# A change to a kernel

A Trainium2 kernel in raw Bass. Each change is traced through the code before it is run; then its result is given, and at the end why.

## The inputs

From the reference program:

~~~python
kernel_name = 'mk_macaron_d2_jaxref_r8_f82ae6'
~~~

The reference program's inputs, by name, type and shape:

~~~text
L0_attn_x: float32 [8, 512, 128]
L0_attn_q_w1: float32 [128, 128]
L0_attn_q_b1: float32 [128]
L0_attn_q_w2: float32 [128, 128]
L0_attn_q_b2: float32 [128]
L0_attn_k_w1: float32 [128, 128]
L0_attn_k_b1: float32 [128]
L0_attn_k_w2: float32 [128, 128]
L0_attn_k_b2: float32 [128]
L0_attn_v_w: float32 [128, 128]
L0_attn_v_b: float32 [128]
L0_attn_g_w: float32 [128, 128]
L0_attn_g_b: float32 [128]
L0_attn_p_w: float32 [128, 128]
L0_attn_p_b: float32 [128]
L0_ffn_gate_w: float32 [128, 24]
L0_ffn_gate_b: float32 [24]
L0_ffn_w1: float32 [24, 128, 512]
L0_ffn_b1: float32 [24, 512]
L0_ffn_w2: float32 [24, 512, 128]
L0_ffn_b2: float32 [24, 128]
L1_attn_wq: float32 [128, 128]
L1_attn_wk: float32 [128, 128]
L1_attn_wv: float32 [128, 128]
L1_ffn_router_w: float32 [128, 8]
L1_ffn_router_b: float32 [8]
L1_ffn_sw1: float32 [128, 256]
L1_ffn_sb1: float32 [256]
L1_ffn_sw2: float32 [256, 128]
L1_ffn_sb2: float32 [128]
L1_ffn_rw1: float32 [8, 128, 256]
L1_ffn_rb1: float32 [8, 256]
L1_ffn_rw2: float32 [8, 256, 128]
L1_ffn_rb2: float32 [8, 128]
~~~

## The kernel

This version passes the check below. Parts that the changes do not touch are left out, as marked.

~~~python
from collections import defaultdict, namedtuple
from contextlib import ExitStack
import concourse.bass as bass
import numpy as np
from concourse import mybir
F32 = mybir.dt.float32
F16 = mybir.dt.float16
I32 = mybir.dt.int32
ALU = mybir.AluOpType
ACT = mybir.ActivationFunctionType
AX = mybir.AxisListType
SYNC, TENSOR = mybir.EngineType.SP, mybir.EngineType.PE
P = 128
D = 128
BATCHES, SEQ = 8, 512
STREAMS = 2
SB = BATCHES // STREAMS
BT = SEQ // P
# ... lines 19 to 31 left out
LOW_ROW = 32
BIAS_ROWS = 2 * LOW_ROW
class Layer:
    def __init__(self, name, experts, hidden, teams):
        self.name, self.E, self.H, self.teams = name, experts, hidden, teams
# ... lines 37 to 51 left out
L0 = Layer("l0", 24, 512, 1)
L1 = Layer("l1", 8, 256, 2)
MAX_TILES = max(l.tiles * l.teams for l in (L0, L1))
assert L1.tiles <= L0.tiles and L0.teams == 1
LAYER = [L0, L0, L1, L1]
# ... lines 57 to 69 left out
    at, out = 0, {}
# ... lines 71 to 74 left out
WCOL, WCOLS = columns([(m, D) for m in MATS] + [
    ("sw1", L1.H), ("sw2", L1.chunks * D), ("q_b1", 1), ("k_b1", 1), ("v_b", 1), ("g_b", 1), ("sb1", L1.chunks)])
BCOL, BCOLS = columns([("b2_0", D), ("b2_1", D), ("q_b2", D), ("k_b2", D), ("p_b", D), ("sb2", D),
                       ("w1_last0", L0.H), ("w1_last1", L1.H)])
BIAS_KEPT = BCOL["w1_last0"][0]
BIAS_PIECES = [(lo, min(lo + SEQ, end)) for start, end in ((0, BIAS_KEPT), (BIAS_KEPT, BCOLS)) for lo in range(start, end, SEQ)]
CCOL, CCOLS = columns([("ident", P), ("rev0", L0.E), ("rev1", L1.E), ("iota", 1), ("one", 1),
                       ("gate_w0", L0.E), ("gate_w1", L1.E), ("gate_b0", L0.E), ("gate_b1", L1.E),
                       ("heads", D), ("causal", P), ("cos", SEQ), ("sin", SEQ)])
TABLES = CCOL["heads"][0]
HCOL, HCOLS = columns([("before", P), ("ones", P)] + [(f"carry{p}", LAYER[p].E * (part_tiles(p) + 1)) for p in range(ROUNDS)] + [("select", L0.E * P), ("select_cut", L0.E * P)])
HALF_KEPT = HCOL["select"][0]
LATE_SETS, LATE_ROWS = 4, 1
Ev = namedtuple("Ev", "kind s p i")
PE, SC, VE, GP, SY, DMA = "TensorE", "ScalarE", "VectorE", "GpSimd", "SyncE", "DMA"
# ... lines 90 to 96 stand in the diff
ZERO_PACE = 6.0
ZERO_PARTS = [[(0, range(L0.groups))] + [(n, range(L1.groups)) for n in range(1, L1.teams)],
              [(0, range(g, g + 2)) for g in range(0, L0.groups, 2)] + [(n, range(L1.groups)) for n in range(1, L1.teams)]]
def norm_lead(norm):
    return norm._replace(i=norm.i - norm.i % 2) if norm.p == 0 else norm
def norm_end(lead):
    return lead._replace(i=lead.i + 1) if lead.p == 0 else lead
def zeroed_groups(ev):
    return ZERO_PARTS[ev.s][ev.i]
SCORE_BANKS = 3
SCORE_TILES = [(0, 1, 3 * P), (2, 1, 0), (1, 2, 0), (3, 0, 0)]
W1_PARTS = [Ev("w1_0", 0, 0, e) for e in range(L0.E)] + [Ev("w1_1", 0, 0, u) for u in range(L1.E // L1.unit)]
# ... lines 109 to 113 left out
         "ca_flip": (SCORE_BANKS, SC), "ca_out": (1, VE)}
def copied(kib):
    return [(SY, 0.45, 0.0), (DMA, kib / 250, 2.0)]
def work(ev):
    layer = LAYER[min(ev.p, ROUNDS - 1)]
    tokens = part_tiles(min(ev.p, ROUNDS - 1))
    n = layer.E * tokens / 1000
    more = ev.kind == "r_slot" and not first_part(ev.p, ev.i)
    unit = layer.unit
    fixed = {
        "load_x": [copied(210)], "load_const": [copied(90)], "load_tables": [copied(500)], "load_weights": [copied(880)],
        "load_half": [copied(200)], "load_select": [copied(600)],
# ... lines 126 to 132 stand in the diff
        "shared1": [[(PE, 1.85, 0.2), (SC, 1.3, 0.15)]], "shared2": [[(PE, 2.1, 0.2), (VE, 0.7, 0.1)]],
        "r_soft": [[(VE, 0.6, 0.1), (SC, 1.6, 0.1)]], "r_norm": [[(VE, 0.7, 0.1)]],
        "r_top": [[(VE, 1.0 + 5 * n, 0.1)]], "r_gap": [[(VE, 0.2, 0.1), (SC, 1.6, 0.1)]],
        "r_rank": [[(VE, 0.6 + 3 * n, 0.1), (PE, 0.3 + n, 0.2)]], "r_slot": [[(VE, 3.4 + 9 * n if more else 2.2 + 5 * n, 0.1)]],
        "r_page": [[(VE, 1.5, 0.1)]],
        "r_share": [[(VE, 0.8, 0.1)]], "r_end": [[(VE, 0.5, 0.1), (PE, 0.1, 0.2)]], "r_send": [[(VE, 0.3, 0.1)]],
        "scatter": [[(GP, 1.27 * TOP_K * tokens, 2.2)]], "gather": [[(GP, 1.27 * TOP_K * BT, 2.4)]], "add": [[(VE, 2.4, 0.1)]],
        "regs": [[(PE, 0.1, 0.7)], [(SY, 1.2, 0.1)]],
        "bring": [[(SY, 0.45 * unit + 0.08, 0.0), (DMA, 0.9, 2.0)]],
        "fetch": [[(SY, 1.3, 0.0), (DMA, 1.1, 2.0)]],
        "l1": [[(PE, 0.75, 0.22), (SC, 0.62, 0.16)]], "l2": [[(PE, 1.04 if unit == 1 else 1.09, 0.22)]], "ystore": [[(SC, 0.55, 0.15)] + copied(256)],
        "la_qk": [[(PE, 1.85, 0.2), (SC, 1.3, 0.15)]], "la_vg": [[(PE, 1.85, 0.2), (SC, 1.3, 0.15)]],
# ... lines 145 to 151 left out
        "store": [copied(256)],
# ... lines 153 to 161 left out
        self.at, self.before, self.landings = {}, {}, {None: 0}
# ... lines 163 to 167 left out
        self.at[user], self.before[user] = self.free.pop(0)
# ... lines 169 to 174 left out
class Process:
    def __init__(self, steps, rank, parent=None):
        self.steps, self.rank, self.parent, self.children = steps, rank, parent, 0
# ... lines 178 to 182 left out
class Plan:
    def __init__(self):
        self.lines = {e: Engine() for e in (PE, SC, VE, GP, SY, DMA)}
# ... lines 186 to 193 left out
        for rank, steps in [((-1,), self.prepare())] + [((s,), self.stream(s)) for s in range(STREAMS)]:
            self.spawn(steps, rank)
# ... lines 196 to 201 left out
    def paces(self):
        steps = [(end, ev) for _, end, ev in self.lines[PE].given if ev.kind in TENSOR_STEPS]
        after, n = {}, 0
        for start, end, ev in self.lines[GP].given:
            if ev.kind == "zeros":
                continue
            pairs = BT * len(of_part(ev.p, ev.i)) if ev.kind == "scatter" else BT
            for pair in range(pairs):
                while n < len(steps) and steps[n][0] <= start + (end - start) * pair / pairs - AHEAD:
# ... lines 211 to 216 left out
    def spawn(self, steps, rank, parent=None):
        process = Process(steps, rank, parent)
        self.at(self.now, lambda: self.advance(process))
    def advance(self, process):
# ... lines 221 to 231 left out
        elif isinstance(told, Join):
            process.children = len(told.courses)
            for n, steps in enumerate(told.courses):
                self.spawn(steps, process.rank + (n,), process)
# ... lines 236 to 238 left out
        elif isinstance(told, Take):
            told.pool.asked.append((process.rank, len(told.pool.at), told, process))
# ... lines 241 to 267 left out
    def start(self, run, process):
        chains = work(run.ev)
        left = [len(chains)]
        def next_of(chain):
# ... lines 272 to 282 left out
            self.lines[engine].queue.append((rank_on(engine, run.ev, process.rank), self.count, length, run.ev, ended))
# ... lines 284 to 292 left out
        _, _, length, ev, ended = first
# ... lines 294 to 300 left out
    def stage(self, kind, s, p, i, hooks=None):
        ev, hooks = Ev(kind, s, p, i), dict(hooks or {})
        n, reader = BANKS.get(kind, (0, None))
        users = [(ev, j) for j in range(n)]
        if n:
            yield Take(self.banks, users, 1)
        if reader:
            more = hooks.get(reader)
            def read():
                for user in users:
                    self.give(self.banks, user)
                if more:
                    more()
            hooks[reader] = read
        yield Run(ev, hooks)
    def prepare(self):
        def load(kind, s=0, i=0):
            yield from self.stage(kind, s, 0, i)
            self.mark((kind, s, i))
        def part(n):
            ev = W1_PARTS[n]
            yield Take(self.raw, [ev], 1)
            yield from self.stage(*ev)
            yield Await(["bias"])
            yield from self.stage("split" + ev.kind[2:], 0, 0, ev.i, {PE: lambda: self.give(self.raw, ev)})
# ... lines 326 to 331 stand in the diff
            self.spawn(load("load_x", 0, b), rank)
        for kind in ("load_half", "load_bias", "load_cut"):
            self.spawn(load(kind), rank)
        yield Sleep(4.0)
        parts = [part(n) for n in range(len(W1_PARTS))]
        for n, steps in enumerate(parts):
            self.spawn(steps, (0, 2, n))
            if n == 3:
                yield Sleep(6.0)
                self.spawn(load("zero"), rank)
                yield Sleep(6.5)
        yield Await([("load_bias", 0, 0), ("load_cut", 0, 0)])
        for i in range(2):
            yield from self.stage("bias", 0, 0, i)
        self.mark("bias")
        yield Sleep(20)
        for b in range(SB):
            self.spawn(load("load_x", 1, b), rank)
        self.spawn(self.zeros(), rank)
        yield Await([("split", len(W1_PARTS) // 2)])
        self.spawn(load("load_select"), rank)
# ... lines 353 to 356 left out
        for kind, i in (("load_tables", 0), ("load_weights", 0), ("load_select", 1)):
            yield from load(kind, 0, i)
    def zeros(self):
        for s, i in [(1, i) for i in range(len(ZERO_PARTS[1]))] + [(0, i) for i in range(1, len(ZERO_PARTS[0]))]:
            yield from self.stage("zero", s, 0, i)
            self.mark(("zero", s, i))
# ... lines 363 to 369 left out
    def normed(self, role, s, p, b):
# ... lines 371 to 378 left out
        yield from self.stage(*norm)
# ... lines 380 to 383 left out
        def turning():
            yield from self.stage(*turn, {SC: lambda: self.mark(turn)})
            self.give(self.xn, norm)
            self.mark(("sent", s, p, b, role))
        self.spawn(turning(), (2 * p + s, 0, b))
# ... lines 389 to 396 left out
    def gate(self, s, p, b):
# ... lines 398 to 400 left out
        layer, turn = LAYER[p], Ev("turn_g", s, p, b)
        read = self.readers(2 if layer is L1 else 1, turn)
        def shared():
            yield from self.stage("shared1", s, p, b, read)
            yield from self.stage("shared2", s, p, b, {PE: lambda: self.give(self.sets_for(p), Ev("set", s, p, b))})
            self.mark(("shared", s, p, b))
        if layer is L1:
            self.spawn(shared(), (2 * p + s, 1, b))
        yield from self.stage("score", s, p, b, read)
    def combine(self, s, p, b):
        users = [Ev("got", s, p, 2 * b + pair) for pair in range(2)]
        yield Take(self.got, users, 2 * TOP_K)
        yield from self.stage("gather", s, p, b)
        if p and LAYER[p - 1] is L1:
            yield Await([("shared", s, p - 1, b)])
        yield from self.stage("add", s, p, b)
        for user in users:
            self.give(self.got, user)
    def linear(self, s, p, b):
# ... lines 420 to 422 left out
        def others():
            yield from self.stage("la_vg", s, p, b, read)
# ... lines 425 to 428 left out
        self.spawn(others(), (2 * p + s, 1, b))
        yield from self.stage("la_qk", s, p, b, read)
        yield from self.stage("la_second", s, p, b)
        yield from self.stage("la_soft", s, p, b, {VE: soft})
        yield from self.stage("la_heads", s, p, b)
        yield Await([("la_vg", s, p, b)])
        yield from self.stage("la_mix", s, p, b)
        yield from self.stage("la_moved", s, p, b)
        yield from self.stage("la_out", s, p, b, {PE: lambda: self.give(self.sets, user)})
    def causal(self, s, p, b):
        yield from self.normed("a", s, p, b)
        read = self.readers(3, Ev("turn_a", s, p, b))
        yield Join([self.stage(kind, s, p, b, read) for kind in ("ca_q", "ca_k", "ca_v")])
        for kind in ("ca_score", "ca_flip", "ca_out"):
            yield from self.stage(kind, s, p, b)
    def batch(self, s, p, b):
# ... lines 445 to 448 left out
        if p == ROUNDS:
            yield from self.stage("store", s, p, b)
# ... lines 451 to 463 left out
    def places(self, s, p, q):
        layer, user = LAYER[p], Ev("set", s, p, SB + q)
        turn = lambda kind, hooks=None: self.stage(kind, s, p, q, hooks)
# ... lines 467 to 473 left out
        for k in range(TOP_K):
            yield from self.stage("r_top", s, p, TOP_K * q + k)
# ... lines 476 to 482 left out
        def scatter():
            yield Await([("sent", s, p, b, "g") for b in of_part(p, q)])
            if p == 0:
                yield Await([("zero", s, i) for i, (n, _) in enumerate(ZERO_PARTS[s]) if n == 0])
# ... lines 487 to 489 left out
        self.spawn(scatter(), (2 * p + s, 0, q))
# ... lines 491 to 493 left out
    def route(self, s, p, team):
        layer = LAYER[p]
        turn = lambda kind, hooks=None: self.stage(kind, s, p, team, hooks)
# ... lines 497 to 502 left out
        self.spawn(shares(), (2 * p + s, 2, team))
    def experts(self, s, p, team):
        layer = LAYER[p]
        per_group = BT // layer.unit
        units = range(team * layer.units, (team + 1) * layer.units)
        rank, turn = (2 * p + s, 3, team), Ev("experts", s, p, team)
        left = {g: per_group for g in layer.rows(team)}
        def fetch(g):
            user = Ev("fetch", s, p, g)
            yield Take(self.turned, [user], 1)
            yield from self.stage(*user)
# ... lines 514 to 518 left out
        def bring(unit):
            yield from self.stage("bring", s, p, unit)
            self.mark(Ev("bring", s, p, unit))
        def brings():
            yield Await(["split"])
            for unit in units:
                if unit % (LOAD_GROUPS * per_group) == units[0] % (LOAD_GROUPS * per_group):
                    yield from self.stage("regs", s, p, unit // per_group)
                ev = Ev("bring", s, p, unit)
                yield Take(self.second, [ev], layer.unit)
                self.spawn(bring(unit), rank)
        def second(unit):
            g, bring = unit // per_group, Ev("bring", s, p, unit)
            yield from self.stage("l2", s, p, unit)
# ... lines 533 to 540 left out
            if not left[g]:
                y = Ev("ystore", s, p, g)
                yield Take(self.y, [y], 1)
                yield from self.stage(*y, {SC: lambda: self.give(self.banks, (Ev("out", s, p, g), 0))})
                self.give(self.y, y)
                self.mark(y)
        def first(unit):
# ... lines 548 to 551 left out
            yield from self.stage("l1", s, p, unit, {PE: made})
            self.spawn(second(unit), rank)
        self.spawn(fetches(), rank)
        self.spawn(brings(), rank)
        yield Take(self.tensor, [turn], 1)
        for unit in units:
# ... lines 558 to 562 left out
            self.spawn(first(unit), rank)
# ... lines 564 to 574 left out
    def ranked(self, steps, rank):
        key = ("ranked", self.count, rank)
# ... lines 577 to 580 left out
        self.spawn(course(), rank)
# ... lines 582 to 595 left out
def rank_on(engine, ev, rank):
# ... lines 597 to 599 left out
    if engine == PE:
        return (expert, ev.kind == "l1") + rank
    return (not expert, False) + rank
class Signal:
    def __init__(self, sem, order, raises, s=None):
        self.sem, self.value, self.raises = sem, {}, raises
        total = 0
        for ev in order:
# ... lines 608 to 610 left out
    def after(self, ev, j=None):
        n = self.raises[ev.kind] if j is None else j + 1
        return self, self.value[ev] + n
    def after_all(self, evs):
        return self, max(self.after(ev)[1] for ev in evs)
class Lane:
    def __init__(self, engine):
        self.do, self.passed = engine, {}
    def wait_ge(self, signal, value):
        if self.passed.get(signal, 0) < value:
            self.passed[signal] = value
            self.do.wait_ge(signal.sem, value)
class Landing:
    def __init__(self, sem, pool):
        self.sem, self.pool = sem, pool
    def after(self, user):
        return self, 16 * self.pool.landings[user]
# ... lines 628 to 631 left out
def block_parts(words, hidden):
    v = words.bitcast(F16)
    return v[:, 0:hidden], v[:, hidden:2 * hidden], v[:, 2 * hidden:2 * hidden + P]
def macaron_program(nc, x_in, w_in, bias_in, const_in, half_in, w1_0, w2_0, w1_1, w2_1, x_out):
    with ExitStack() as ctx:
        plan = Plan()
        def sb(name, shape, dt):
            return ctx.enter_context(nc.sbuf_tensor(name, shape, dt))
        def bank(name, shape=(P, SEQ), dt=F32):
            return ctx.enter_context(nc.psum_tensor(name, list(shape), dt))
        def slots(name, n, shape=(SEQ,), dt=F32):
            mem = sb(name, [P, n, *shape], dt)
            return [mem[:, i] for i in range(n)]
        x_res = [sb(f"x_res{s}", [P, NT, D], F32) for s in range(STREAMS)]
# ... lines 646 to 652 stand in the diff
        tile_expert = [sb(f"tile_expert{s}", [1, 2, MAX_TILES], I32) for s in range(STREAMS)]
        xn_mem, xt_mem = slots("xn", 2), slots("xt", 2)
# ... lines 655 to 661 stand in the diff
        xt_mem += [late[:, 6 * LATE_SETS + LATE_ROWS + i] for i in range(LATE_ROWS)]
        rows_sent = sb("rows_sent", [P, STREAMS * SB, SEQ], F32)
        rows_mem = [rows_sent[:, i] for i in range(STREAMS * SB)]
        score_mem = slots("scores", STREAMS, (L0.E * NT,))
        got_mem = slots("got", plan.got.n)
        turned_mem = slots("turned", plan.turned.n)
        second_mem, hid_mem = slots("second", plan.second.n), slots("hid", plan.hid.n)
        y_pair = sb("y", [P, plan.y.n * SEQ], F32)
        y_mem = [y_pair[:, i * SEQ:(i + 1) * SEQ] for i in range(plan.y.n)]
        raw_mem = hid_mem + second_mem
        bias_high_mem = y_pair.bitcast(F16)
        norm_mem = slots("norm", 2, (11 * 2 * BT,))
        route_small = {L0: slots("route_l0", STREAMS, (2, 96)), L1: slots("route_l1", STREAMS * L1.teams, (2, 40))}
        route_wide = slots("route_wide", STREAMS * L1.teams, (4 * L1.E * L1.nt + L1.E,))
# ... lines 676 to 682 stand in the diff
        y_dram = {layer: [[nc.dram_tensor(f"y_{layer.name}{s}_{n}", [layer.tiles * P, D], F32, kind="Internal").ap()
                           for n in range(layer.teams)] for s in range(STREAMS)] for layer in (L0, L1)}
        heads_dram = [nc.dram_tensor(f"heads{i}", [HEADS, D, SEQ // HEADS], F32, kind="Internal").ap() for i in range(BATCHES)]
        def wcol(name):
# ... lines 687 to 692 stand in the diff
            return bias_part(*BCOL[name])
        def ccol(name):
            return const[:, CCOL[name][0]:CCOL[name][1]]
        def hcol(name):
            return half[:, HCOL[name][0]:HCOL[name][1]]
        def block_of(layer, e):
            return block_parts(blocks[layer][:, e * layer.block:(e + 1) * layer.block], layer.H)
        def x_view(ap, s, b):
            return ap[s * SB + b].rearrange("(t p) d -> p t d", p=P)
        def x_of(ev):
            return x_res[ev.s][:, BT * ev.i:BT * ev.i + BT, :]
        def bank_of(ev, j=0):
            return banks[plan.banks.at[ev, j]]
        def set_of(ev, b):
            pool, user = plan.sets_for(ev.p), Ev("set", ev.s, ev.p, b)
            mem, small = (late_set_mem, late_set_small) if pool is plan.late_sets else (set_mem, set_small)
            i = pool.at[user]
            return [mem[i][:, n, :] for n in range(mem[i].shape[1])], small[i]
# ... lines 711 to 714 left out
        def halves(rows):
            return rows.bitcast(F16).rearrange("p (t h d) -> p t h d", t=BT, h=2)
        def raw_of(ev):
            return plan.raw.at[Ev("w1" + ev.kind[5:], *ev[1:])]
        def route_parts(ev, q):
            layer, nt = LAYER[ev.p], part_tiles(ev.p)
            E, n, by_token = layer.E, layer.E * nt, "p (t e) -> p t e"
            if layer is L0:
                mem, _ = set_of(ev, SB + q)
                picks, wide, marks = mem[0:TOP_K], mem[2], mem[3]
            else:
                mem = route_wide[ev.s * layer.teams + q]
                picks, wide, marks = [mem[:, n * k:n * k + n] for k in range(TOP_K)], mem[:, n * TOP_K:], mem[:, n * (TOP_K + 1):]
# ... lines 728 to 730 left out
            mark, total = [marks.bitcast(F16)[:, m * k:m * k + m].rearrange("p (e t) -> p e t", e=E) for k in range(2)]
# ... lines 732 to 736 left out
        def pages_of(ev):
            E, mem = LAYER[ev.p].E, page_mem[ev.s]
            return [mem[:, E * n:E * n + E] for n in range(8)], [mem[:, 8 * E + n:8 * E + n + 1] for n in range(3)]
# ... lines 740 to 748 left out
        def signal(name, engine, s=None, **raises):
            return Signal(ctx.enter_context(nc.semaphore(name)), plan.order[engine], raises, s)
        def signals(name, engine, **raises):
            return [signal(f"{name}{s}", engine, s, **raises) for s in range(STREAMS)]
# ... lines 753 to 758 left out
        const_loaded, tables_loaded, weights_loaded, half_loaded, bias_loaded, cut_loaded = (
            Loaded(n + "_loaded") for n in ("const", "tables", "weights", "half", "bias", "cut"))
# ... lines 761 to 784 left out
        w1_part = signal("w1_part", PE, split_0=1, split_1=1)
        xt_done = signals("xt_done", SC, turn_a=1, turn_g=1)
        rows_high = signals("rows_high", SC, turn_g=1)
        shared_gelu = signals("shared_gelu", SC, shared1=2)
        route_exp = signals("route_exp", SC, r_soft=1)
        gap_exp = signals("gap_exp", SC, r_gap=1)
        attn_gelu = signals("attn_gelu", SC, la_qk=2, la_vg=2)
        attn_exp = signals("attn_exp", SC, la_soft=4, ca_score=len(SCORE_TILES))
        attn_copy = signals("attn_copy", SC, ca_v=1, ca_flip=len(SCORE_TILES))
        w1_high = signal("w1_high", SC, split_0=1, split_1=L1.unit)
        bias_high = signal("bias_high", SC, bias=1)
        hidden_gelu = signals("hidden_gelu", SC, l1=1)
        y_copied = signals("y_copied", SC, ystore=1)
        norm_done = signals("norm_done", VE, norm_a=1, norm_g=1)
# ... lines 799 to 804 stand in the diff
        exp_asked = signals("exp_asked", VE, r_soft=1)
        gap_made = signals("gap_made", VE, r_gap=1)
        counted = signals("counted", VE, r_rank=1)
        rank_read = signals("rank_read", VE, r_slot=1)
        slots_ready = signals("slots_ready", VE, r_slot=1)
        paged = signals("paged", VE, r_page=1)
        experts_counted = signals("experts_counted", VE, r_end=1)
        experts_named = signals("experts_named", VE, r_send=1)
        routed = signals("routed", VE, r_share=1)
        attn_sized = signals("attn_sized", VE, la_second=2)
        soft_done = signals("soft_done", VE, la_soft=2)
        masked = signals("masked", VE, la_heads=1)
        mixed = signals("mixed", VE, la_mix=2)
# ... lines 818 to 823 left out
        zero_made = signal("zero_made", GP, zeros=1)
# ... lines 825 to 903 left out
        def score_parts(mem, i):
            where = [(mem[3][:, 0:P], mem[2][:, 3 * P:4 * P]), (mem[1][:, 0:2 * P], mem[1][:, 2 * P:4 * P]),
                     (mem[2][:, 0:3 * P], mem[3][:, P:4 * P]), (mem[0], mem[5])]
# ... lines 907 to 909 left out
        def tensor_program():
# ... lines 911 to 923 left out
            def cut_last(ev, layer):
# ... lines 925 to 927 left out
                t.wait_ge(cut_loaded, 16)
# ... lines 929 to 931 left out
                for i in range(layer.unit):
                    e, at = ev.i * layer.unit + i, slice(i * layer.H, (i + 1) * layer.H)
                    t.do.matmul(bk[:, at], ccol("ident"), raw[:, at], start=True, stop=False)
                    m = t.do.matmul(bk[:, at], select_cut[:, P * e:P * e + P], last, start=False, stop=True)
# ... lines 936 to 953 left out
            def shared2(ev):
# ... lines 955 to 957 left out
                for at in spans(BT):
                    t.do.matmul(bk[:, at], first_select, bcol("sb2"), start=True, stop=False)
# ... lines 960 to 962 left out
            def rank(ev):
                E = LAYER[ev.p].E
# ... lines 965 to 967 left out
                t.wait_ge(half_loaded, HALF_DONE)
# ... lines 969 to 986 left out
            def linear_second(ev):
                hidden = set_of(ev, ev.i)[0][0:2]
                for j, (mat, b2) in enumerate((("q2", "q_b2"), ("k2", "k_b2"))):
# ... lines 990 to 992 left out
                    for at in spans(BT):
                        t.do.matmul(bk[:, at], first_select, bcol(b2), start=True, stop=False)
# ... lines 995 to 1008 left out
                t.do.matmul(bank_of(ev, 1)[:, 0:1], mix[:, 0:D], ccol("one"), start=True, stop=True).then_inc(attn_made[ev.s].sem, 1)
# ... lines 1010 to 1012 left out
            def linear_out(ev):
# ... lines 1014 to 1016 left out
                for at in spans(BT):
                    t.do.matmul(bk[:, at], first_select, bcol("p_b"), start=True, stop=False)
# ... lines 1019 to 1037 left out
            def causal_flip(ev):
                mem, _ = set_of(ev, ev.i)
                for n, (i, at, col) in enumerate(SCORE_TILES):
                    probs, _ = score_parts(mem, i)
# ... lines 1042 to 1046 left out
            def causal_out(ev):
                mem, _ = set_of(ev, ev.i)
                v, bk = mem[4], bank_of(ev)
                bank_free(ev)
                t.wait_ge(*attn_copy[ev.s].after(Ev("ca_v", *ev[1:])))
                for n, (i, _, _) in enumerate(SCORE_TILES):
                    _, flipped = score_parts(mem, i)
# ... lines 1054 to 1066 left out
            def block_for(ev, j):
                layer = LAYER[ev.p]
                return blocks[layer][:, bass.ds(place[ev.s, ev.p][ev.i * layer.unit + j], layer.block)]
            def layer1(ev):
                layer = LAYER[ev.p]
                H, C = layer.H, layer.chunks
                first = ev.i * layer.unit
                rows = Ev("fetch", ev.s, ev.p, first // BT)
                X = turned_mem[plan.turned.at[rows]].bitcast(F16).rearrange("p (h t n) -> p t h n", t=BT, h=2)
# ... lines 1076 to 1080 left out
                for j in range(layer.unit):
                    xh, xl = X[:, (first + j) % BT, 0, :], X[:, (first + j) % BT, 1, :]
                    high, low, _ = block_parts(block_for(ev, j), H)
                    for c, at in enumerate(spans(C)):
                        out = hb[:, j * H + c * P:j * H + c * P + P]
                        t.do.matmul(out, high[:, at], xh, start=True, stop=False)
                        t.do.matmul(out, high[:, at], xl, start=False, stop=False)
                        m = t.do.matmul(out, low[:, at], xh, start=False, stop=True)
                m.then_inc(hidden_made[ev.s].sem, 1)
            def layer2(ev):
                layer = LAYER[ev.p]
                H, C = layer.H, layer.chunks
                first = ev.i * layer.unit
                l1, bring, group = Ev("l1", *ev[1:]), Ev("bring", *ev[1:]), Ev("out", ev.s, ev.p, first // BT)
                second = second_mem[plan.second.at[bring]]
                hid, ob = hid_mem[plan.hid.at[l1]], bank_of(group)
                t.wait_ge(*hidden_gelu[ev.s].after(l1))
                t.wait_ge(*second_landed[plan.second.at[bring]].after(bring))
                t.wait_ge(*bias_split.after(BIAS_DONE))
# ... lines 1100 to 1106 stand in the diff
                        m = t.do.matmul(out, hid[:, at], second[:, at], start=False, stop=(c == C - 1))
                m.then_inc(expert_out[ev.s].sem, 1)
            place = {}
            for ev in plan.order[PE]:
                kind = ev.kind if ev else None
                if kind in ("split_0", "split_1"):
                    cut_last(ev, L0 if kind == "split_0" else L1)
                elif kind in ("turn_a", "turn_g"):
                    turn(ev, kind[-1])
                elif kind == "score":
                    score(ev)
                elif kind == "shared1":
                    shared1(ev)
                elif kind == "shared2":
                    shared2(ev)
                elif kind == "r_rank":
                    rank(ev)
# ... lines 1124 to 1155 left out
        def scalar_program():
# ... lines 1157 to 1169 left out
            def shared1(ev):
# ... lines 1171 to 1173 left out
                for c in range(L1.chunks):
                    a.wait_ge(*shared_hidden[ev.s].after(ev, c))
                    g = a.do.activation(set_of(ev, ev.i)[0][c], bank_of(ev, c)[:, :], ACT.Gelu, bias=wcol("sb1")[:, c:c + 1])
# ... lines 1177 to 1186 left out
            def linear_first(ev, first, biases):
                before_set(a, ev, ev.i)
                for j, b1 in enumerate(biases):
                    a.wait_ge(*attn_made[ev.s].after(ev, j))
                    g = a.do.activation(set_of(ev, ev.i)[0][first + j], bank_of(ev, j)[:, :], ACT.Gelu, bias=wcol(b1))
                    g.then_inc(attn_gelu[ev.s].sem, 1)
            def linear_soft(ev):
# ... lines 1194 to 1198 left out
                for j, mag in enumerate(mags):
                    a.wait_ge(*attn_exp[ev.s].after(ev, j))
                    a.do.activation(mag, mag, ACT.Ln, bias=ccol("one")).then_inc(attn_exp[ev.s].sem, 1)
# ... lines 1202 to 1205 left out
            def causal_exp(ev):
                mem, small = set_of(ev, ev.i)
                a.wait_ge(*score_topped[ev.s].after(ev))
                for i, at, col in SCORE_TILES:
                    probs, _ = score_parts(mem, i)
                    e = a.do.activation(probs, bank_of(ev, at)[:, col:col + P * i + P], ACT.Exp, bias=small[:, BT + i:BT + i + 1],
                                        scale=ATTN_SCALE, accum_out=small[:, 2 * BT + i:2 * BT + i + 1])
                    e.then_inc(attn_exp[ev.s].sem, 1)
            def causal_flip(ev):
                mem, _ = set_of(ev, ev.i)
                for i, at, col in SCORE_TILES:
                    _, flipped = score_parts(mem, i)
# ... lines 1218 to 1220 left out
            def split_w1(ev, layer):
                bk = bank_of(ev)
                a.wait_ge(*w1_part.after(ev))
                for i in range(layer.unit):
                    high = block_of(layer, ev.i * layer.unit + i)[0]
                    a.do.activation(high, bk[:, i * layer.H:(i + 1) * layer.H], ACT.Copy, scale=W_SCALE).then_inc(w1_high.sem, 1)
            def high_biases(ev):
                a.wait_ge(bias_loaded, 16 * len(BIAS_PIECES))
                for r, (lo, hi) in bias_pieces(ev):
                    raw, upper, lower = turned_mem[r][:, 0:hi - lo], slice(0, LOW_ROW), slice(LOW_ROW, BIAS_ROWS)
                    a.do.activation(bias_part(lo, hi)[upper], raw[upper], ACT.Copy, scale=1 / SEL_VALUE)
                    m = a.do.activation(bias_high_mem[lower, lo:hi], raw[lower], ACT.Copy, scale=1 / SEL_VALUE)
# ... lines 1233 to 1249 left out
            for ev in plan.order[SC]:
# ... lines 1251 to 1276 left out
                elif kind == "bias":
                    high_biases(ev)
                elif kind == "l1":
                    hidden(ev)
                elif kind == "ystore":
                    copy_y(ev)
        def vector_program():
            v = Lane(nc.vector)
            steps = [0]
            def then(m):
                m.then_inc(step.sem, 1)
                steps[0] += 1
                v.wait_ge(step, steps[0])
            def x_current(ev):
                old = x_written(ev)
                if old is None:
# ... lines 1293 to 1299 stand in the diff
                    m = v.do.scalar_tensor_tensor(bias_part(lo, hi)[low], turned_mem[r][low, 0:hi - lo], 1 / SEL_VALUE, bias_high_mem[low, lo:hi],
                                                  ALU.mult, ALU.subtract)
                m.then_inc(bias_split.sem, 1)
            def split_w1(ev, layer):
                bk = bank_of(ev)
                for i in range(layer.unit):
                    high, low, _ = block_of(layer, ev.i * layer.unit + i)
                    v.wait_ge(*w1_high.after(ev))
                    m = v.do.scalar_tensor_tensor(low, bk[:, i * layer.H:(i + 1) * layer.H], W_SCALE, high, ALU.mult, ALU.subtract)
                    m.then_inc(w1_low.sem, 1)
            def roots(ev, batches, mean_var, rstd, others):
                n = BT * len(batches)
                stats, var, sq = others[:, 0:6 * n], others[:, 6 * n:7 * n], others[:, 7 * n:8 * n]
# ... lines 1313 to 1360 left out
            def score(ev):
                layer = LAYER[ev.p]
                E = layer.E
# ... lines 1364 to 1414 left out
            def route_rank(ev):
                _, nt, _, O, _, mark, total = route_parts(ev, ev.i)
                flat = "p e t -> p (e t)"
                v.wait_ge(half_loaded, HALF_DONE)
# ... lines 1419 to 1431 left out
            def route_slot(ev):
                layer, q = LAYER[ev.p], ev.i
                E = layer.E
# ... lines 1435 to 1437 left out
                rank, R = bk[:, 0:n].rearrange(by_expert, e=E), wide[:, 0:n].rearrange(by_expert, e=E)
                v.wait_ge(*ranked[ev.s].after(ranks))
                v.wait_ge(*counted[ev.s].after(ranks))
                v.wait_ge(half_loaded, HALF_DONE)
# ... lines 1442 to 1447 left out
                if first_part(ev.p, q):
                    then(v.do.tensor_tensor_scan(end, hcol("ones")[:, 0:E], now, 0.0, ALU.mult, ALU.add))
                    then(v.do.tensor_tensor(off, end, now, ALU.subtract))
                    m = v.do.scalar_tensor_tensor(R, off.unsqueeze(2).to_broadcast(over), float(P), rank, ALU.mult, ALU.add)
                else:
# ... lines 1453 to 1457 left out
                    then(v.do.scalar_tensor_tensor(T, rank, 1 / P, pages.unsqueeze(2).to_broadcast(over), ALU.mult, ALU.is_lt))
                    then(v.do.tensor_tensor(T, T, scratch.unsqueeze(2).to_broadcast(over), ALU.mult))
                    then(v.do.tensor_tensor(T, T, off.unsqueeze(2).to_broadcast(over), ALU.add))
                    m = v.do.scalar_tensor_tensor(R, T, float(P), rank, ALU.mult, ALU.add)
# ... lines 1462 to 1547 left out
            def linear_second(ev):
                mem, _ = set_of(ev, ev.i)
                for j in range(2):
                    bk = bank_of(ev, j)[:, :]
                    v.wait_ge(*attn_made[ev.s].after(ev, j))
                    v.do.tensor_scalar(mem[j].bitcast(I32), bk.bitcast(I32), SIGN_BIT, None, ALU.bitwise_or).then_inc(attn_sized[ev.s].sem, 1)
            def linear_soft(ev):
                mem, _ = set_of(ev, ev.i)
                for j in range(2):
                    v.wait_ge(*attn_exp[ev.s].after(ev, 2 + j))
                    bk = bank_of(Ev("la_second", *ev[1:]), j)[:, :]
                    v.do.scalar_tensor_tensor(mem[j], bk, 0.0, mem[j], ALU.max, ALU.add).then_inc(soft_done[ev.s].sem, 1)
# ... lines 1560 to 1584 left out
            def causal_rope(ev, at):
                mem, _ = set_of(ev, ev.i)
                a, c = mem[at], mem[at + 1]
# ... lines 1588 to 1605 left out
                v.do.tensor_scalar(neg, top, -ATTN_SCALE, None, ALU.mult).then_inc(score_topped[ev.s].sem, 1)
            def causal_inverse(ev):
                small = set_of(ev, ev.i)[1]
                v.wait_ge(*attn_exp[ev.s].after(Ev("ca_score", *ev[1:])))
                v.do.reciprocal(small[:, 3 * BT:4 * BT], small[:, 2 * BT:3 * BT]).then_inc(inverted[ev.s].sem, 1)
            def causal_out(ev):
                small, bk = set_of(ev, ev.i)[1], bank_of(ev)
                v.wait_ge(*attn_made[ev.s].after(ev))
                v.wait_ge(*inverted[ev.s].after(Ev("ca_flip", *ev[1:])))
                x_current(ev)
                for i, at in enumerate(spans(BT)):
                    x = x_res[ev.s][:, BT * ev.i + i, :]
                    m = v.do.scalar_tensor_tensor(x, bk[:, at], small[:, 3 * BT + i:3 * BT + i + 1], x, ALU.mult, ALU.add)
# ... lines 1619 to 1625 stand in the diff
                elif kind in ("norm_a", "norm_g"):
                    norm(ev)
                elif kind == "turn_g":
                    low_rows(ev)
                elif kind == "score":
                    score(ev)
                elif kind == "shared2":
                    shared2(ev)
                elif kind == "r_soft":
                    route_softmax(ev)
                elif kind == "r_norm":
                    route_normalise(ev)
# ... lines 1638 to 1671 left out
                elif kind == "ca_out":
                    causal_out(ev)
        def gpsimd_program():
            g = Lane(nc.gpsimd)
            paces = plan.paces()
            tensor_signals = {"turned": turned, "scored": scored, "shared_hidden": shared_hidden, "shared_out": shared_out, "attn_made": attn_made,
                              "hidden_made": hidden_made, "expert_out": expert_out}
            def keep_pace(ev, pair):
                step = paces[ev, pair]
                if step:
                    g.wait_ge(*tensor_signals[TENSOR_STEPS[step.kind]][step.s].after(step))
            def zero(ev):
                last = rows_sent.bitcast(F16).rearrange("p n (t h d) -> p (n t) h d", t=BT, h=2)[:, :, :, LAST]
                g.do.memset(last[:, :, 0], X_SCALE)
                g.do.memset(last[:, :, 1], 0.0)
                g.do.memset(zeros, 0.0).then_inc(zero_made.sem, 1)
            def scatter(ev):
                s, team, sent = ev.s, ev.i // PARTS[ev.p], [Ev("turn_g", ev.s, ev.p, b) for b in of_part(ev.p, ev.i)]
                g.wait_ge(*zero_made.after(Ev("zeros", 0, 0, 0)))
                g.wait_ge(*rows_high[s].after_all(sent))
                g.wait_ge(*rows_low[s].after_all(sent))
                g.wait_ge(*slots_ready[s].after(Ev("r_slot", *ev[1:])))
                if ev.p == 0 or team > 0 and ev.p == LAYER.index(L1):
                    g.wait_ge(rows_zeroed[s][team], zero_landings(s, team))
                if ev.p:
                    for n in reversed(LAYER[ev.p - 1].rows(team_before(ev, team))):
                        fetch = Ev("fetch", s, ev.p - 1, n)
                        g.wait_ge(*fetch_landed[plan.turned.at[fetch]].after(fetch))
                for n, b in enumerate(of_part(ev.p, ev.i)):
                    rows = rows_mem[SB * s + b].bitcast(F16)
                    for i in range(BT):
# ... lines 1703 to 1726 left out
            for ev in plan.order[GP]:
                kind = ev.kind if ev else None
                if kind == "zeros":
                    zero(ev)
# ... lines 1731 to 1734 left out
        def sync_program():
            y = Lane(nc.sync)
            def load(ev):
                layer = (L0, L1)[ev.i % 2]
                if ev.kind == "load_x":
                    x = x_res[ev.s][:, BT * ev.i:BT * ev.i + BT, :]
                    y.do.dma_start(x, x_view(x_in, ev.s, ev.i)).then_inc(x_loaded[ev.s][ev.i].sem, 16)
                elif ev.kind == "load_const":
                    y.do.dma_start(const[:, 0:TABLES], const_in[:, 0:TABLES]).then_inc(const_loaded.sem, 16)
                elif ev.kind == "load_tables":
                    y.do.dma_start(const[:, TABLES:CCOLS], const_in[:, TABLES:CCOLS]).then_inc(tables_loaded.sem, 16)
                elif ev.kind == "load_weights":
# ... lines 1747 to 1761 stand in the diff
                raw, n = plan.raw.at[ev], layer.unit
                old = plan.raw.before[ev]
                if old:
                    y.wait_ge(*w1_part.after(split_of(old)))
                src = source[ev.i * n:ev.i * n + n].rearrange("e d h -> d e h")
                y.do.dma_start(raw_mem[raw].rearrange("p (e h) -> p e h", e=n), src).then_inc(raw_loaded[raw].sem, 16)
            def zero_rows(ev):
                n, groups = zeroed_groups(ev)
                y.wait_ge(*zero_made.after(Ev("zeros", 0, 0, 0)))
                dst = rows_dram[ev.s][n][groups[0] * SEQ:(groups[-1] + 1) * SEQ].rearrange("(n p a) c -> p n (a c)", p=P, a=BT)
                src = zeros.bitcast(F16).unsqueeze(1).to_broadcast([P, len(groups), BT * 2 * D])
                y.do.dma_start(dst, src).then_inc(rows_zeroed[ev.s][n].sem, 16)
# ... lines 1774 to 1782 left out
            def bring_second(ev, expert):
                layer = LAYER[ev.p]
                H, slot = layer.H, plan.second.at[ev]
# ... lines 1786 to 1791 left out
                for j in range(layer.unit):
                    dst = second_mem[slot][:, j * H:(j + 1) * H].unsqueeze(1)
                    y.do.dma_start(dst, w2[:, bass.ds(expert[ev.i * layer.unit + j], 1)]).then_inc(second_landed[slot].sem, 16)
            def fetch(ev):
# ... lines 1796 to 1804 left out
                dst = turned_mem[slot].bitcast(F16).rearrange("p (h n) -> p h n", h=2)
                y.do.dma_start_transpose(dst, dram_rows(rows_dram, ev)).then_inc(fetch_landed[slot].sem, 16)
            def store_y(ev):
# ... lines 1808 to 1815 left out
                dst = dram_rows(y_dram[layer], ev).rearrange("(t p) d -> p t d", p=P)
                y.do.dma_start(dst, tiles(y_mem[slot])).then_inc(y_stored[slot].sem, 16)
# ... lines 1818 to 1831 left out
            for ev in plan.order[SY]:
# ... lines 1833 to 1839 left out
                elif kind == "zero":
# ... lines 1841 to 1861 left out
def constants():
    f = np.float32
    c = np.zeros((P, CCOLS), f)
# ... lines 1865 to 1878 left out
    h = np.zeros((P, HCOLS), np.float16)
# ... lines 1880 to 1883 left out
    sel = np.zeros((P, L0.E, P), np.float16)
    for e in range(L0.E):
        sel[e, e, :] = sel[LOW_ROW + e, e, :] = SEL_VALUE
    h[:, HCOL["select"][0]:HCOL["select"][1]] = sel.reshape(P, -1)
    cut = -sel
    cut[:, :, LAST] = 0
    h[:, HCOL["select_cut"][0]:HCOL["select_cut"][1]] = cut.reshape(P, -1)
    return c, h
def second_blocks(layer, w2):
    return w2.reshape(layer.E, layer.chunks, P, D).transpose(0, 2, 1, 3).reshape(layer.E, P, layer.H)
def kernel(**inputs):
# ... lines 1895 to 1903 left out
    w = np.zeros((P, WCOLS), np.float32)
# ... lines 1905 to 1911 left out
    rows = np.zeros((BIAS_ROWS, BCOLS), np.float32)
# ... lines 1913 to 1915 left out
        for at in (0, LOW_ROW):
# ... lines 1917 to 1930 left out
~~~

## The check

Each version is built for the chip and then run in the instruction-level simulator with its race detector on. The run must end, and the outputs must be finite and agree with the reference within bounds. A version can fail by a data race, a semaphore race, a deadlock, NaN or inf, wrong values, a read of memory that it has not written, or a refusal by the build. The simulator fills memory that was never written with NaN and refuses most reads of bytes that still belong to an earlier tile.

## Change 1, to the kernel above

~~~diff
--- before.py
+++ after.py
@@ -90,7 +90,7 @@
 WEIGHTS_AHEAD = 3
 LOAD_GROUPS = 2
 POLL = 0.4
-AHEAD = 2.0
+AHEAD = 1.0
 RAW_BUFFERS = 10
 EARLY_SETS, EARLY_BUFFERS = 3, 4
 BIAS_SET, ZERO_SET = 1, EARLY_SETS - 1
@@ -126,7 +126,7 @@
         "load_bias": [copied(300)], "load_cut": [copied(300)], "bias": [[(SC, 2.4, 0.1), (VE, 1.2, 0.1)]],
         "w1_0": [copied(220)], "w1_1": [copied(220)], "split_0": [[(PE, 1.15, 0.2), (SC, 0.6, 0.1), (VE, 0.7, 0.1)]],
         "split_1": [[(PE, 1.2, 0.2), (SC, 0.7, 0.1), (VE, 0.8, 0.1)]],
-        "zeros": [[(GP, 0.5, 0.1)]], "zero": ev.kind == "zero" and [copied(290 * len(zeroed_groups(ev)[1]))],
+        "zeros": [[(GP, 0.5, 0.1)]], "empties": [[(VE, 3.0, 0.1)]], "zero": ev.kind == "zero" and [copied(290 * len(zeroed_groups(ev)[1]))],
         "norm_a": [[(VE, 4.0, 0.1)]], "norm_g": [[(VE, 4.0 if ev.p else 1.15 if ev.i % 2 else 5.4, 0.1)]],
         "turn_a": [[(PE, 0.5, 0.2), (SC, 0.55, 0.15)]], "turn_g": [[(PE, 0.5, 0.2), (SC, 1.1, 0.15), (VE, 0.7, 0.1)]],
         "score": [[(PE, 0.55, 0.2), (VE, 0.2, 0.1)]],
@@ -326,6 +326,7 @@
             self.mark(("split", n))
         rank = (-1,)
         self.spawn(self.stage("zeros", 0, 0, 0), rank)
+        self.spawn(self.stage("empties", 0, 0, 0), rank)
         self.spawn(load("load_x", 0, 0), rank)
         self.spawn(load("load_const"), rank)
         for b in range(1, SB):
@@ -646,7 +647,7 @@
         weights = sb("weights", [P, WCOLS], F32)
         const = sb("const", [P, CCOLS], F32)
         half = sb("half", [P, HALF_KEPT], F16)
-        bias = sb("bias", [BIAS_ROWS, BIAS_KEPT], F16)
+        bias = sb("bias", [P, BIAS_KEPT], F16)
         blocks = {layer: sb(f"blocks_{layer.name}", [P, layer.E * layer.block], F32) for layer in (L0, L1)}
         slot_index = [sb(f"slot_index{s}", [P, TOP_K, NT], I32) for s in range(STREAMS)]
         share = [sb(f"share{s}", [P, TOP_K, NT], F32) for s in range(STREAMS)]
@@ -655,7 +656,7 @@
         set_mem = slots("set", EARLY_SETS, (EARLY_BUFFERS, SEQ))
         zeros = set_mem[ZERO_SET][:, 0]
         startup = set_mem[BIAS_SET].rearrange("p n c -> p (n c)").bitcast(F16)
-        select_cut, w1_last = startup[0:BIAS_ROWS, 0:L0.E * P], startup[0:BIAS_ROWS, L0.E * P:L0.E * P + BCOLS - BIAS_KEPT]
+        select_cut, w1_last = startup[:, 0:L0.E * P], startup[:, L0.E * P:L0.E * P + BCOLS - BIAS_KEPT]
         late = blocks[L0][:, 0:(6 * LATE_SETS + 2 * LATE_ROWS) * SEQ].rearrange("p (n c) -> p n c", c=SEQ)
         late_set_mem = [late[:, 6 * i:6 * i + 6] for i in range(LATE_SETS)]
         xn_mem += [late[:, 6 * LATE_SETS + i] for i in range(LATE_ROWS)]
@@ -676,7 +677,7 @@
         page_mem = slots("pages", STREAMS, (8 * L0.E + 3,))
         set_small = slots("set_small", EARLY_SETS, (16,))
         late_set_small = slots("late_set_small", LATE_SETS, (16,))
-        first_select = sb("first_select", [BIAS_ROWS, P], F16)[:, :]
+        first_select = sb("first_select", [P, P], F16)[:, :]
         banks = [bank(f"bank{i}") for i in range(plan.banks.n)]
         rows_dram = [[nc.dram_tensor(f"rows{s}_{n}", [(L1.tiles if n else L0.tiles) * P, 2 * D], F16, kind="Internal").ap()
                       for n in range(L1.teams)] for s in range(STREAMS)]
@@ -687,6 +688,8 @@
             return weights[:, WCOL[name][0]:WCOL[name][1]]
         def bias_part(lo, hi):
             return bias[:, lo:hi] if lo < BIAS_KEPT else w1_last[:, lo - BIAS_KEPT:hi - BIAS_KEPT]
+        def selects_of(layer):
+            return blocks[layer][:, :].bitcast(F16).rearrange("p (e c) -> p e c", e=layer.E)[:, :, 2 * layer.H:2 * layer.H + P]
         def bias_pieces(ev):
             return [(2 * ev.i + j, BIAS_PIECES[2 * ev.i + j]) for j in range(2)]
         def bcol(name):
@@ -799,6 +802,7 @@
         rows_low = signals("rows_low", VE, turn_g=1)
         scores_done = signals("scores_done", VE, score=1)
         x_done = signals("x_done", VE, shared2=1, add=2, la_out=1, ca_out=1)
+        rows_empty = signal("rows_empty", VE, empties=1)
         bias_split = signal("bias_split", VE, bias=1)
         BIAS_DONE = Ev("bias", 0, 0, 1)
         w1_low = signal("w1_low", VE, split_0=1, split_1=L1.unit)
@@ -1100,7 +1104,7 @@
                 bank_free(group)
                 for j in range(layer.unit):
                     out = ob[:, D * ((first + j) % BT):D * ((first + j) % BT) + D]
-                    select = block_parts(block_for(ev, j), H)[2][0:BIAS_ROWS]
+                    select = block_parts(block_for(ev, j), H)[2]
                     t.do.matmul(out, select, bcol("b2_0" if layer is L0 else "b2_1"), start=True, stop=False)
                     for c in range(C):
                         at = slice(j * H + c * P, j * H + c * P + P)
@@ -1293,7 +1297,12 @@
                     v.wait_ge(x_loaded[ev.s][ev.i], 16)
                 else:
                     v.wait_ge(*x_done[ev.s].after(old))
+            def empty_rows(ev):
+                for mem in (select_cut, w1_last, bias[:, :], first_select, selects_of(L0), selects_of(L1)):
+                    m = v.do.memset(mem[BIAS_ROWS:P], 0.0)
+                m.then_inc(rows_empty.sem, 1)
             def split_biases(ev):
+                v.wait_ge(*rows_empty.after(Ev("empties", 0, 0, 0)))
                 v.wait_ge(*bias_high.after(ev))
                 low = slice(LOW_ROW, BIAS_ROWS)
                 for r, (lo, hi) in bias_pieces(ev):
@@ -1619,7 +1628,9 @@
                 m.then_inc(x_done[ev.s].sem, 1)
             for ev in plan.order[VE]:
                 kind = ev.kind if ev else None
-                if kind == "bias":
+                if kind == "empties":
+                    empty_rows(ev)
+                elif kind == "bias":
                     split_biases(ev)
                 elif kind in ("split_0", "split_1"):
                     split_w1(ev, L0 if kind == "split_0" else L1)
@@ -1747,15 +1758,15 @@
                     y.do.dma_start(weights[:, :], w_in).then_inc(weights_loaded.sem, 16)
                 elif ev.kind == "load_half":
                     y.do.dma_start(half[:, :], half_in[:, 0:HALF_KEPT]).then_inc(half_loaded.sem, 16)
-                    y.do.dma_start(first_select, half_in[0:BIAS_ROWS, HALF_KEPT:HALF_KEPT + P]).then_inc(half_loaded.sem, 16)
+                    y.do.dma_start(first_select[0:BIAS_ROWS], half_in[0:BIAS_ROWS, HALF_KEPT:HALF_KEPT + P]).then_inc(half_loaded.sem, 16)
                 elif ev.kind == "load_cut":
                     lo, hi = HCOL["select_cut"]
-                    y.do.dma_start(select_cut, half_in[0:BIAS_ROWS, lo:hi]).then_inc(cut_loaded.sem, 16)
+                    y.do.dma_start(select_cut[0:BIAS_ROWS], half_in[0:BIAS_ROWS, lo:hi]).then_inc(cut_loaded.sem, 16)
                 elif ev.kind == "load_bias":
                     for r, (lo, hi) in enumerate(BIAS_PIECES):
                         y.do.dma_start(turned_mem[r][0:BIAS_ROWS, 0:hi - lo], bias_in[:, lo:hi]).then_inc(bias_loaded.sem, 16)
                 elif ev.kind == "load_select":
-                    dst = blocks[layer][0:BIAS_ROWS, :].bitcast(F16).rearrange("p (e c) -> p e c", e=layer.E)[:, :, 2 * layer.H:2 * layer.H + P]
+                    dst = selects_of(layer)[0:BIAS_ROWS]
                     src = half_in[0:BIAS_ROWS, HALF_KEPT:HALF_KEPT + layer.E * P].rearrange("p (e c) -> p e c", c=P)
                     y.do.dma_start(dst, src).then_inc(select_loaded[layer].sem, 16)
             def load_w1(ev, layer, source):
~~~

### Trace

1. The diff, hunk by hunk.
 - `AHEAD` goes 2.0 to 1.0. It is used in `paces()`, which feeds the GpSimd `keep_pace` waits.
 - `work` gains `"empties"`, a VectorE stage of 3.0.
 - `prepare` spawns stage `empties` (0,0,0).
 - `bias` goes from 64 to 128 partitions.
 - `select_cut` and `w1_last` become full-partition views of `set_mem[BIAS_SET]`.
 - `first_select` goes from 64 to 128 partitions.
 - `selects_of(layer)` is a new strided view of `blocks[layer]`.
 - A new semaphore `rows_empty` is raised once by VectorE.
 - `layer2` drops the `[0:BIAS_ROWS]` cut of `select`.
 - `empty_rows` adds six memsets of partitions 64..127, and `split_biases` waits for them.
 - The VectorE dispatch gains the new kind.
 - Three loads cut their destination to partitions 0..63.

2. Plan side. Does `empties` get into the VectorE order, ahead of `bias`? `self.spawn(self.stage("empties", 0, 0, 0), rank)` runs at time 0, before `yield Sleep(4.0)`. No bank is printed for it, so no `Take` on banks is expected. `bias` runs only after `Await([("load_bias", 0, 0), ("load_cut", 0, 0)])`. VectorE is therefore given `empties` from 0 to about 3, and `bias` much later. `split_biases` waits for an increment made earlier on its own queue, so it cannot block itself. The event waited on, `Ev("empties", 0, 0, 0)`, equals the staged one, and `raises` is `empties=1` against one `then_inc(..., 1)`. The value is 1 both ways.

3. Does the 3.0 stage displace anything on VectorE? The first `load_x` costs 0.45 + 210/250 + 2.0, about 3.3, so the first norm becomes ready after `empties` is done. A shift would in any case only regenerate the plan, and the waits on the engines' signals are derived from it.

4. `AHEAD`. The loop takes PE steps with `steps[n][0] <= start + (end - start) * pair / pairs - AHEAD`. With 1.0, GpSimd waits for PE steps planned to end at least 1.0 before the pair, where before it was 2.0. Can this close a cycle? Each such edge still points from a later planned time to an earlier one. A PE step whose planned end precedes the pair cannot, in the plan, need the scatter or gather that ends after that pair. The wait value is `after(step)` on a monotone signal, met by PE increments only. The pace waits only add order, so a stronger one removes no ordering. The bodies of unseen waits could be stricter than the plan, but no printed line shows this. Closed as far as the printed lines go.

5. Space. `bias` and `first_select` gain partitions, not bytes per partition. SBUF allocation reserves the same bytes on all 128, so the total does not grow. Inside `startup`, `select_cut` takes 24·128 = 3072 halves and `w1_last` 512 + 256 = 768. Together they are 3840 halves, 7680 bytes, within the set's 4·512·4 = 8192. The `y_pair` and `turned_mem` users are untouched.

6. Shapes of `selects_of`. `L0.block` holds 2·512 + 128 = 1152 halves, and the view takes columns 1024..1151 of each of 24 blocks. L1 takes columns 512..639 of each of 8 blocks. `block_parts` reads exactly `v[:, 2 * hidden:2 * hidden + P]`, so the memset and the read name the same bytes. Slicing `[BIAS_ROWS:P]` gives start partition 64 and 64 partitions with dim 0 stepping one row, a legal SBUF operand. An fp16 memset into SBUF on VectorE meets no PSUM word rule.

7. Matmul operands. In `layer2`, `select` is now [128, 128] and `bcol("b2_0"...)` is `bias[:, lo:hi]`, [128, 128]. The contraction is 128 on both sides, and `block_for` has 128 partitions. `first_select` with `bcol("sb2")`, `bcol(b2)` or `bcol("p_b")` gives 128 against 128. In `cut_last`, `select_cut[:, ...]` has 128. `last` is defined in lines left out. The printed matmul passes `last` whole against the 128-row `select_cut`, so an uncut `bcol` or `w1_last` also has 128. The names allow nothing more.

8. Are any rows 64..127 read unwritten? The stationary and moving operands by name:
 - `select_cut`: memset.
 - `w1_last`: memset, all 768 columns.
 - `bias`: memset, all `BIAS_KEPT` columns.
 - `first_select`: memset.
 - Select columns of both block tensors: memset.
 Every product in rows 64..127 is 0·0, so sums are unchanged. Rows 0..63 still come from the DMAs and the ACT and VectorE splits.

9. Is each PE read ordered after the memsets? `then_inc(rows_empty.sem, 1)` hangs on the sixth memset only. The Trainium skill, under PSUM, says the VectorE queue is strict FIFO and that engine-attached increments fire on completion. The five earlier memsets precede it on that datapath. `split_biases` then waits for `rows_empty` before raising `bias_split`. `layer2` has `t.wait_ge(*bias_split.after(BIAS_DONE))` before its select matmul, which closes the chain for blocks and `bias`. For `cut_last`, the bias wait falls in lines left out; `shared2`, `linear_second` and `linear_out` have none of their own and lean on an earlier wait on PE. Each already reads low rows that only `split_biases` writes, and any value of `bias_split` of 1 or more already implies the memsets. The chain therefore holds for whichever bias step is named.

10. Do the memsets race with the new narrower DMAs? `load_half`, `load_cut` and `load_select` write partitions 0..63 of the same columns, while the memsets write 64..127. These are disjoint bytes. The DMA counts stay the same: two increments for `half_loaded`, one each for `cut_loaded` and `select_loaded`. `high_biases` writes rows 0..31 of `bias`, and `split_biases` rows 32..63. Those are also disjoint.

11. Do the memsets race with the block splits? `split_w1` on ACT and VectorE writes `high` and `low`, columns 0..2H-1 of each block. The memset covers 2H..2H+127, so no byte is shared.

12. Reuse of the same memory later. `late` covers (6·4 + 2)·512 = 13312 words of `blocks[L0]`'s 24·576 = 13824, so it overlaps the L0 select rows 64..127. Late users can write only once the L0 experts have finished on PE, since they already overwrite high and low there. The last `layer2` came after `bias_split`, hence after the memset, and PE has finished reading by then. The L1 blocks are not in `late`. For `set_mem[BIAS_SET]`, the later owner must wait for the PE cuts that read `select_cut`. Those come after `bias_split`. The guard is partly in lines left out, but rows 0..63 of the same columns already need it. The formerly unused rows 64..127 gain a PE reader with the same last read, so the same guard covers them.

13. Could another user touch those bytes before the memset? It is the first VectorE work and waits on nothing. The earliest other writer of set 1 would be a pool user, which the startup reservation holds back. GpSimd's `zeros` lies in `set_mem[ZERO_SET]`, index 2, not index 1.

14. One semaphore more. The exact total cannot be formed from the printed lines.

15. Weighing. No fault stands. The riskiest new access is the full-partition matmul read of `select_cut` and the block select columns, whose rows 64..127 only the new memsets write. It is closed by `v.wait_ge(*rows_empty.after(...))` ahead of `bias_split`, on which PE waits. The remaining risk is the closer pacing and the lines left out. The forecast is a pass.

Verdict before the run: it passes the check (chance of passing: 89 in 100).

### Result

The version passed the check. It also gave the right result on a Trainium2 chip.

## Why change 1 passed

A near version failed with a data race:

~~~text
RaceCondition: Serialization hazard (Pool instruction with Q7 core 4 writing SBUF partitions 64-79 then Pool instruction with Q7 core 0 writing SBUF partitions 64-79): the earlier instruction is Pool instruction #7 and engine Pool is only synchronized with Pool instructions through #4 when the current instruction issues; two Q7 cores both reading, or both writing, the same 16 SBUF partitions at the same time can corrupt data and hang the Pool engine (seen on trn2 hardware). Make the Pool engine wait for the earlier instruction's completion before it issues the current one.
Earlier instruction:
I-36249 :  PL Memset out=[dt.float32@set_set+4096:[[6144, 128], [1, 512]]] mode=Const constant=0 
[cut]
~~~

From that version to this one (the hunks that bear on the fault; one other is left out):

~~~diff
--- before.py
+++ after.py
@@ -127,5 +127,5 @@
         "w1_0": [copied(220)], "w1_1": [copied(220)], "split_0": [[(PE, 1.15, 0.2), (SC, 0.6, 0.1), (VE, 0.7, 0.1)]],
         "split_1": [[(PE, 1.2, 0.2), (SC, 0.7, 0.1), (VE, 0.8, 0.1)]],
-        "zeros": [[(GP, 0.5, 0.1)]], "zero": ev.kind == "zero" and [copied(290 * len(zeroed_groups(ev)[1]))],
+        "zeros": [[(GP, 0.5, 0.1)]], "empties": [[(VE, 3.0, 0.1)]], "zero": ev.kind == "zero" and [copied(290 * len(zeroed_groups(ev)[1]))],
         "norm_a": [[(VE, 4.0, 0.1)]], "norm_g": [[(VE, 4.0 if ev.p else 1.15 if ev.i % 2 else 5.4, 0.1)]],
         "turn_a": [[(PE, 0.5, 0.2), (SC, 0.55, 0.15)]], "turn_g": [[(PE, 0.5, 0.2), (SC, 1.1, 0.15), (VE, 0.7, 0.1)]],
@@ -327,4 +327,5 @@
         rank = (-1,)
         self.spawn(self.stage("zeros", 0, 0, 0), rank)
+        self.spawn(self.stage("empties", 0, 0, 0), rank)
         self.spawn(load("load_x", 0, 0), rank)
         self.spawn(load("load_const"), rank)
@@ -802,4 +803,5 @@
         scores_done = signals("scores_done", VE, score=1)
         x_done = signals("x_done", VE, shared2=1, add=2, la_out=1, ca_out=1)
+        rows_empty = signal("rows_empty", VE, empties=1)
         bias_split = signal("bias_split", VE, bias=1)
         BIAS_DONE = Ev("bias", 0, 0, 1)
@@ -1296,5 +1298,10 @@
                 else:
                     v.wait_ge(*x_done[ev.s].after(old))
+            def empty_rows(ev):
+                for mem in (select_cut, w1_last, bias[:, :], first_select, selects_of(L0), selects_of(L1)):
+                    m = v.do.memset(mem[BIAS_ROWS:P], 0.0)
+                m.then_inc(rows_empty.sem, 1)
             def split_biases(ev):
+                v.wait_ge(*rows_empty.after(Ev("empties", 0, 0, 0)))
                 v.wait_ge(*bias_high.after(ev))
                 low = slice(LOW_ROW, BIAS_ROWS)
@@ -1622,5 +1629,7 @@
             for ev in plan.order[VE]:
                 kind = ev.kind if ev else None
-                if kind == "bias":
+                if kind == "empties":
+                    empty_rows(ev)
+                elif kind == "bias":
                     split_biases(ev)
                 elif kind in ("split_0", "split_1"):
@@ -1687,8 +1696,5 @@
                 g.do.memset(last[:, :, 0], X_SCALE)
                 g.do.memset(last[:, :, 1], 0.0)
-                g.do.memset(zeros, 0.0)
-                for empty in (select_cut, w1_last, bias[:, :], first_select, selects_of(L0), selects_of(L1)):
-                    m = g.do.memset(empty[BIAS_ROWS:P], 0.0)
-                m.then_inc(zero_made.sem, 1)
+                g.do.memset(zeros, 0.0).then_inc(zero_made.sem, 1)
             def scatter(ev):
                 s, team, sent = ev.s, ev.i // PARTS[ev.p], [Ev("turn_g", ev.s, ev.p, b) for b in of_part(ev.p, ev.i)]
~~~

The easiest place to break was the clearing of partitions 64 to 127, which the widened matmuls now read. Here it stands on VectorE: `m = v.do.memset(mem[BIAS_ROWS:P], 0.0)` for six views, and `m.then_inc(rows_empty.sem, 1)` on the last. `split_biases` waits on `rows_empty` before it raises `bias_split`, and `layer2` waits on `bias_split`. The Trainium skill's PSUM page calls the VectorE queue strict FIFO.

The near version put the same six memsets in GpSimd's `zero`, straight after `g.do.memset(zeros, 0.0)`, with no wait between. The message states the deciding rule: two Q7 cores writing the same 16 partitions must be separated by a completion wait. The core numbers in it follow from counting the cores from the operand's start partition. `zeros` starts at partition 0, so core 4 writes 64 to 79; `empty[BIAS_ROWS:P]` starts at 64, so core 0 writes 64 to 79. The printed earlier instruction, `set_set+4096` with `[1, 512]`, fits `zeros`. The later one is cut from the message; likely it is the first of the six, on `select_cut`. The bytes differ; the partitions are what collide. In this version, GpSimd's `zero` again holds only its three full-height memsets.

The trace in hindsight. The forecast was right. Steps 8, 9 and 10 decided it: every new row is cleared, ordered before the bias split, and disjoint from the loads. The trace never considered why the clearing sits on VectorE rather than beside GpSimd's `zeros`; step 13 touches `zeros` only by its slot. The numbers recount: 3072 and 768 halves, 7680 of 8192 bytes, 13312 of 13824 words. One slip is in step 1, repeated in step 10's "new narrower DMAs": only `load_half` and `load_cut` gain a cut, and it keeps the 64 partitions that they wrote before, while `load_select` already had `[0:BIAS_ROWS]`. The finding that the loads and memsets are disjoint stands. Steps 4, 7, 9 and 12 rested partly on left-out lines: the pacing, the shape of `last`, the PE waits before `cut_last`, and the guard on reuse of the set. Step 13's startup reservation was a guess. The result settles those doubts for this build, and the chip run gave the right result.

To carry over. When a change adds a memset over upper partitions only, check its engine: on GpSimd, next to an instruction with another start partition that writes some of the same partitions, different Q7 cores meet on the same 16 partitions unless a completion wait or an explicit drain stands between them, even where the bytes differ.
